# A change to a kernel

A Trainium2 kernel in raw Bass. Each change is traced through the code before it is run; then its result is given, and at the end why.

## The inputs

From the reference program:

~~~python
kernel_name = 'mk_cond_resid_d4_seqx_r4_c06ce8'
~~~

The reference program's inputs, by name, type and shape:

~~~text
x: float32 [32, 256, 256]
cond_1024: float32 [32, 256]
L0_cond_W_z: float32 [256, 256]
L0_cond_U_z: float32 [256, 256]
L0_cond_C_z: float32 [256, 256]
L0_cond_b_z: float32 [256]
L0_cond_W_r: float32 [256, 256]
L0_cond_U_r: float32 [256, 256]
L0_cond_C_r: float32 [256, 256]
L0_cond_b_r: float32 [256]
L0_cond_W: float32 [256, 256]
L0_cond_U: float32 [256, 256]
L0_cond_C: float32 [256, 256]
L0_cond_b: float32 [256]
L1_cond_W: float32 [256, 512]
L1_cond_b: float32 [256]
L1_cond_alpha: float32 [256]
L2_cond_W_f: float32 [256, 256]
L2_cond_b_f: float32 [256]
L2_cond_W_i: float32 [256, 256]
L2_cond_b_i: float32 [256]
L2_cond_W_h: float32 [256, 256]
L2_cond_b_h: float32 [256]
L3_cond_base_up: float32 [256, 256]
L3_cond_base_down: float32 [256, 256]
L3_cond_ln_gamma: float32 [256]
L3_cond_ln_beta: float32 [256]
L3_cond_W1: float32 [256, 256]
L3_cond_bias1: float32 [256]
L3_cond_W2: float32 [256, 8192]
L3_cond_bias2: float32 [8192]
~~~

## The kernel

This version passes the check below.

~~~python
import concourse.bass as bass
from concourse import mybir
from contextlib import ExitStack
B, T, D, R = 32, 256, 256, 8
P = 128
HALVES, SLABS, BLK = 2, 4, 32
SLAB = D // SLABS
SLOT = 4
BODY = 2 * SLOT
T_PAD = T + BODY
GB = 4
GROUPS = B // GB
COLS = 2 * T
EPS, LN_EPS = 1e-8, 1e-5
def build_program(nc, io):
    fp32, bf16 = mybir.dt.float32, mybir.dt.bfloat16
    ALU, ACT = mybir.AluOpType, mybir.ActivationFunctionType
    ctx = ExitStack()
    with ctx:
        def sb(name, shape, dt=fp32):
            return ctx.enter_context(nc.sbuf_tensor(name, shape, dt))
        def pb(name, shape):
            return ctx.enter_context(nc.psum_tensor(name, shape, fp32))
        def sem(name):
            return ctx.enter_context(nc.semaphore(name))
        wx = sb("wx", [P, HALVES, SLABS, 3, SLAB])
        cx = sb("cx", [P, HALVES, SLABS, 3, SLAB])
        urz = sb("urz", [P, HALVES, SLABS, 2, SLAB])
        uh = sb("uh", [P, HALVES, SLABS, SLAB])
        wz1 = sb("wz1", [P, HALVES, SLABS, SLAB])
        wh1 = sb("wh1", [P, HALVES, SLABS, SLAB])
        bias_rows = sb("bias_rows", [P, 4, SLAB])
        cond_f = sb("cond_f", [P, HALVES, B])
        leak = sb("leak", [P, HALVES, B])
        const_row = sb("const_row", [P, 4, SLAB])
        rest1 = sb("rest1", [P, 4, SLAB])
        rest2 = sb("rest2", [P, 4, SLAB])
        const_parts = [sb(f"const_part{n}", [P, 4, SLAB], bf16) for n in range(3)]
        ident = sb("ident", [P, P], bf16)
        x_in = sb("x_in", [P, 2, SLOT, HALVES, B])
        rz = sb("rz", [P, 2, 2, SLAB])
        cand = sb("cand", [P, 2, SLAB])
        h = sb("h", [P, 2, SLAB])
        h_f = sb("h_f", [P, 2, HALVES, B])
        x1_f = sb("x1_f", [P, 2, HALVES, B])
        rh = sb("rh", [P, 2, SLAB])
        rh_f = sb("rh_f", [P, 2, HALVES, B])
        zh = sb("zh", [P, 2, SLAB])
        kept = sb("kept", [P, 2, SLAB])
        moved = sb("moved", [P, 2, SLAB])
        gate = sb("gate", [P, 2, SLAB])
        gate_f = sb("gate_f", [P, 2, HALVES, B])
        gx = sb("gx", [P, 2, HALVES, B])
        leaked = sb("leaked", [P, 2, HALVES, B])
        pre1 = sb("pre1", [P, 2, HALVES, B])
        h1_f = sb("h1_f", [P, 2, HALVES, B])
        x2 = sb("x2", [P, HALVES, B, T])
        wl2 = sb("wl2", [P, HALVES, 3, HALVES, P])
        bl2 = sb("bl2", [P, 3, HALVES])
        wdown = sb("wdown", [P, HALVES, HALVES, P])
        wup = sb("wup", [P, HALVES, HALVES, P])
        w1 = sb("w1", [P, HALVES, HALVES, P])
        bias1 = sb("bias1", [P, HALVES])
        w2 = sb("w2", [P, 2048])
        bias2_f = sb("bias2_f", [P, 2, R, HALVES])
        bias2_b = sb("bias2_b", [P, 2, 512])
        cond_rows = sb("cond_rows", [P, D])
        cond_slab = sb("cond_slab", [P, SLAB])
        gamma = sb("gamma", [P, SLAB])
        beta = sb("beta", [P, SLAB])
        stats = sb("stats", [P, 6])
        mean_var = sb("mean_var", [P, 2])
        var_eps = sb("var_eps", [P, 1])
        std = sb("std", [P, 1])
        rstd = sb("rstd", [P, 1])
        normed = sb("normed", [P, SLAB])
        scaled = sb("scaled", [P, SLAB])
        ada = sb("ada", [P, SLAB])
        ada_f = sb("ada_f", [P, HALVES, B])
        hid_f = sb("hid_f", [P, HALVES, B])
        rank_in = sb("rank_in", [P, 2, HALVES, B, R])
        rank_b = sb("rank_b", [P, 2, 512])
        rank_out = sb("rank_out", [P, 2, GROUPS, D])
        f_t = sb("f_t", [P, 2, COLS])
        i_t = sb("i_t", [P, 2, COLS])
        c_t = sb("c_t", [P, 2, COLS])
        s_t = sb("s_t", [P, COLS])
        rec = sb("rec", [P, 2, COLS])
        fn = sb("fn", [P, COLS])
        fe = sb("fe", [P, COLS])
        ic = sb("ic", [P, 2, COLS])
        ni = sb("ni", [P, 2, COLS])
        wrev = sb("wrev", [P, COLS])
        wn = urz[:].rearrange("p a b c e -> p (a b c e)")[:, 0:2 * COLS].rearrange("p (k c) -> p k c", k=2)
        csum = cx[:].rearrange("p a b c e -> p (a b c e)")[:, 0:2 * COLS].rearrange("p (k c) -> p k c", k=2)
        dec = sb("dec", [P, COLS])
        hid2 = wx[:].rearrange("p a b c e -> p (a b c e)")[:, 0:2 * COLS].rearrange("p (k c) -> p k c", k=2)
        cond_g = sb("cond_g", [P, HALVES, GB])
        x3 = sb("x3", [P, HALVES, GB, T])
        rin_g = sb("rin_g", [P, 2, HALVES, GB, BLK])
        rout_g = sb("rout_g", [P, 2, D])
        u_s = sb("u_s", [P, T])
        v_s = sb("v_s", [P, T])
        mid = w2[:].rearrange("p (q h t) -> p q h t", q=GB, h=HALVES)
        y = sb("y", [P, 2, HALVES, T])
        banks = [pb(f"bank{n}", [P, 512]) for n in range(8)]
        pre_a = banks[0:2]
        pre_g = banks[2:4]
        weights_in = sem("weights_in")
        tail_in = sem("tail_in")
        w2_in = [sem("w2_in0"), sem("w2_in1")]
        ident_zero, ident_done = sem("ident_zero"), sem("ident_done")
        x_loaded = [sem("x_loaded0"), sem("x_loaded1")]
        const_pre, const_row_done, part_done, rest_done = (
            sem("const_pre"), sem("const_row_done"), sem("part_done"), sem("rest_done"))
        first_pre, first_rz, first_cand, first_h, first_hf = (
            sem("first_pre"), sem("first_rz"), sem("first_cand"), sem("first_h"), sem("first_hf"))
        leak_done = sem("leak_done")
        rz_pre, cand_pre, gate_pre = sem("rz_pre"), sem("cand_pre"), sem("gate_pre")
        rz_done, cand_done, gate_done, h1_done = sem("rz_done"), sem("cand_done"), sem("gate_done"), sem("h1_done")
        rh_done, rhf_done, zh_done, kept_done = sem("rh_done"), sem("rhf_done"), sem("zh_done"), sem("kept_done")
        gatef_done, gx_done, pre1_done = sem("gatef_done"), sem("gx_done"), sem("pre1_done")
        moved_done, h_done, hf_done, x1_done = sem("moved_done"), sem("h_done"), sem("hf_done"), sem("x1_done")
        leaked_done, x2_done = sem("leaked_done"), sem("x2_done")
        ln_step, std_done, ada_done, hid_pre, hid_done = (
            sem("ln_step"), sem("std_done"), sem("ada_done"), sem("hid_pre"), sem("hid_done"))
        w2_used, rin_pre, rin_done, rb_pre, rb_done = (
            sem("w2_used"), sem("rin_pre"), sem("rin_done"), sem("rb_pre"), sem("rb_done"))
        scratch_out, rout_in = sem("scratch_out"), sem("rout_in")
        pad_done = sem("pad_done")
        l2_pre, f_done, i_done, c_done = sem("l2_pre"), sem("f_done"), sem("i_done"), sem("c_done")
        s_done, rec_done, fn_done, fe_done, ic_done, ni_done = (
            sem("s_done"), sem("rec_done"), sem("fn_done"), sem("fe_done"), sem("ic_done"), sem("ni_done"))
        wrev_done, wn_done, csum_done, dec_done, hid2_done, x3_done = (
            sem("wrev_done"), sem("wn_done"), sem("csum_done"), sem("dec_done"), sem("hid2_done"), sem("x3_done"))
        stage_done = sem("stage_done")
        u_pre, u_done, mid_pre, mid_done, v_pre, v_done, out_pre, y_done = (
            sem("u_pre"), sem("u_done"), sem("mid_pre"), sem("mid_done"), sem("v_pre"), sem("v_done"),
            sem("out_pre"), sem("y_done"))
        y_stored = [sem("y_stored0"), sem("y_stored1")]
        WEIGHT_LOADS = [(wx, "wx"), (cx, "cx"), (bias_rows, "bias_rows"), (cond_f, "cond_f"), (urz, "urz"),
                        (uh, "uh"), (wz1, "wz1"), (wh1, "wh1"), (leak, "alpha")]
        TAIL_LOADS = [(cond_rows, "cond_rows"), (cond_slab, "cond_slab"), (gamma, "gamma"), (beta, "beta"),
                      (w1, "w1"), (bias1, "bias1"), (bias2_f, "bias2_f"), (bias2_b, "bias2_b"),
                      (wl2, "wl2"), (bl2, "bl2"), (wdown, "wdown"), (wup, "wup")]
        W2_PIECES = 8
        STAGED = 5
        scratch = io["scratch"]
        block = ctx.enter_context(nc.Block())
        @block.sync
        def _(sp):
            for dst, name in WEIGHT_LOADS:
                sp.dma_start(dst[:], io[name]).then_inc(weights_in, 16)
            for s in range(2):
                sp.dma_start(x_in[:, s], io["x"][:, s * SLOT:(s + 1) * SLOT]).then_inc(x_loaded[s], 16)
            for dst, name in TAIL_LOADS:
                sp.dma_start(dst[:], io[name]).then_inc(tail_in, 16)
            with sp.Fori(0, T // BODY) as n:
                for s in range(2):
                    sp.wait_ge(x1_done, n * BODY + (s + 1) * SLOT)
                    sp.dma_start(x_in[:, s], io["x"][:, bass.ds(n * BODY + BODY + s * SLOT, SLOT)]
                                 ).then_inc(x_loaded[s], 16)
            for k in range(W2_PIECES):
                if k >= 2:
                    sp.wait_ge(w2_used, k - 1)
                half = (k % 2) * 1024
                sp.dma_start(w2[:, half:half + 1024].rearrange("p (h n) -> p h n", h=HALVES),
                             io["w2"][:, :, k * 512:(k + 1) * 512]).then_inc(w2_in[k % 2], 16)
            for k in range(W2_PIECES):
                sp.wait_ge(w2_used, W2_PIECES + k - 1)
                half = (k % 2) * 1024
                sp.dma_start(w2[:, half:half + 1024].rearrange("p (h n) -> p h n", h=HALVES),
                             io["w2"][:, :, 4096 + k * 512:4096 + (k + 1) * 512]
                             ).then_inc(w2_in[k % 2], 16)
            sp.wait_ge(rb_done, 2)
            for q in range(SLABS):
                for w in range(2):
                    sp.dma_start(scratch[w, :, 2 * q:2 * q + 2, :].rearrange("b r d -> b (r d)"),
                                 rank_b[32 * q:32 * q + 32, w, :]).then_inc(scratch_out, 16)
            sp.wait_ge(scratch_out, 16 * 2 * SLABS)
            sp.wait_ge(pad_done, 2)
            for q in range(GB):
                for w in range(2):
                    sp.dma_start(rank_out[32 * q:32 * q + R, w],
                                 scratch[w].rearrange("(g q) r d -> q r g d", q=GB)[q]).then_inc(rout_in, 16)
            sp.sem_inc(y_stored[0], 1)
            sp.sem_inc(y_stored[1], 1)
            with sp.Fori(0, GROUPS) as g:
                for q in range(GB):
                    sp.wait_ge(y_done, g * GB + q + 2)
                    sp.dma_start(io["out"][:, :, bass.ds(g * GB + q, 1), :].rearrange("p h o t -> p h (o t)"),
                                 y[:, q % 2]).then_inc(y_stored[q % 2], 16)
            for s in range(2):
                sp.wait_ge(y_stored[s], 16 * B // 2 + 1)
        @block.gpsimd
        def _(pool):
            pool.memset(ident[:], 0.0).then_inc(ident_zero, 1)
            pool.wait_ge(ident_zero, 1)
            pool.affine_select(out=ident[:], in_=ident[:], compare_op=ALU.not_equal, fill=1.0, base=0,
                               pattern=[[-1, P]], channel_multiplier=1).then_inc(ident_done, 1)
            pool.memset(rin_g[:], 0.0).then_inc(pad_done, 1)
            pool.memset(rank_out[:], 0.0).then_inc(pad_done, 1)
            pool.sem_inc(x2_done, 1)
            pool.sem_inc(y_done, 1)
            pool.wait_ge(leak_done, 1)
            pool.tensor_tensor(leaked[:, 0], leak[:], cond_f[:], ALU.mult).then_inc(leaked_done, 1)
            with pool.Fori(0, T // BODY) as n:
                for u in range(BODY):
                    t = n * BODY + u
                    pool.wait_ge(h1_done, t + 2)
                    pool.tensor_tensor(leaked[:, (u + 1) % 2], leak[:], h1_f[:, u % 2],
                                       ALU.mult).then_inc(leaked_done, 1)
                    pool.tensor_tensor(x2[:, :, :, t], x1_f[:, u % 2], h1_f[:, u % 2],
                                       ALU.add).then_inc(x2_done, 1)
            pool.wait_ge(pad_done, 2)
            pool.wait_ge(rin_done, 4)
            pool.wait_ge(rout_in, 16 * 2 * GB)
            with pool.Fori(0, GROUPS) as g:
                pool.wait_ge(y_done, g * GB + 1)
                for w in range(2):
                    pool.tensor_copy(rin_g[:, w, :, :, 0:R], rank_in[:, w, :, bass.ds(g * GB, GB), :]
                                     ).then_inc(stage_done, 1)
                    pool.tensor_copy(rout_g[:, w, :], rank_out[:, w, bass.ds(g, 1), :]
                                     .rearrange("p o d -> p (o d)")).then_inc(stage_done, 1)
                pool.tensor_copy(cond_g[:], cond_f[:, :, bass.ds(g * GB, GB)]).then_inc(stage_done, 1)
                for unit in range(4):
                    k, c = unit % 2, g * 4 + unit
                    pool.wait_ge(c_done, c + 1)
                    pool.tensor_tensor(ic[:, k], i_t[:, k], c_t[:, k], ALU.mult).then_inc(ic_done, 1)
                    pool.wait_ge(rec_done, c + 1)
                    pool.wait_ge(ic_done, c + 1)
                    pool.tensor_tensor(ni[:, k], ic[:, k], rec[:, k], ALU.mult).then_inc(ni_done, 1)
        @block.scalar
        def _(act):
            act.wait_ge(first_pre, 1)
            act.activation(rz[:, 0].rearrange("p a e -> p (a e)"), pre_a[0][:, 0:128],
                           ACT.Sigmoid).then_inc(first_rz, 1)
            act.activation(cand[:, 0], pre_a[0][:, 128:192], ACT.Tanh).then_inc(first_cand, 1)
            with act.Fori(0, T // BODY) as n:
                for u in range(BODY):
                    t, now, nxt = n * BODY + u, u % 2, (u + 1) % 2
                    act.wait_ge(rz_pre, t + 1)
                    act.activation(rz[:, nxt].rearrange("p a e -> p (a e)"), pre_a[nxt][:, 0:128],
                                   ACT.Sigmoid).then_inc(rz_done, 1)
                    act.wait_ge(gate_pre, t + 1)
                    act.activation(gate[:, now], pre_g[now][:, 0:SLAB], ACT.Sigmoid).then_inc(gate_done, 1)
                    act.wait_ge(cand_pre, t + 1)
                    act.activation(cand[:, nxt], pre_a[nxt][:, 128:192], ACT.Tanh).then_inc(cand_done, 1)
                    act.wait_ge(pre1_done, t + 1)
                    act.activation(h1_f[:, now], pre1[:, now], ACT.Tanh).then_inc(h1_done, 1)
            act.wait_ge(ln_step, 3)
            act.activation(std[:], var_eps[:], ACT.Sqrt).then_inc(std_done, 1)
            act.wait_ge(hid_pre, 1)
            for m in range(HALVES):
                act.activation(hid_f[:, m], banks[4][:, m * B:(m + 1) * B], ACT.Gelu,
                               bias=bias1[:, m:m + 1]).then_inc(hid_done, 1)
            with act.Fori(0, GROUPS) as g:
                for unit in range(4):
                    k, c = unit % 2, g * 4 + unit
                    m = unit % 2
                    for mat, (dst, fun, done) in enumerate(
                            ((f_t, ACT.Sigmoid, f_done), (i_t, ACT.Sigmoid, i_done), (c_t, ACT.Identity, c_done))):
                        act.wait_ge(l2_pre, g * 12 + unit * 3 + mat + 1)
                        if mat == 0 and unit >= 2:
                            act.wait_ge(wn_done, c - 1)
                        act.activation(dst[:, k], banks[(unit * 3 + mat) % 4][:], fun,
                                       bias=bl2[:, mat, m:m + 1]).then_inc(done, 1)
                act.wait_ge(u_pre, g + 1)
                act.activation(u_s[:], banks[4][:, 0:T], ACT.Copy).then_inc(u_done, 1)
                for q in range(GB):
                    act.wait_ge(mid_pre, g * GB + q + 1)
                    act.activation(mid[:, q].rearrange("p h t -> p (h t)"), banks[5 + q % 3][:],
                                   ACT.Gelu).then_inc(mid_done, 1)
                act.wait_ge(v_pre, g + 1)
                act.activation(v_s[:], banks[4][:, 0:T], ACT.Copy).then_inc(v_done, 1)
        @block.vector
        def _(dve):
            dve.wait_ge(weights_in, 16 * len(WEIGHT_LOADS))
            dve.tensor_scalar(leak[:], leak[:], -1.0, 1.0, ALU.mult, ALU.add).then_inc(leak_done, 1)
            dve.tensor_copy(h1_f[:, 1], cond_f[:]).then_inc(h1_done, 1)
            dve.wait_ge(const_pre, 1)
            dve.tensor_tensor(const_row[:, 0:3].rearrange("p a e -> p (a e)"), pre_a[0][:, 0:192],
                              bias_rows[:, 0:3].rearrange("p a e -> p (a e)"), ALU.add).then_inc(const_row_done, 1)
            dve.tensor_copy(const_row[:, 3], bias_rows[:, 3]).then_inc(const_row_done, 1)
            dve.wait_ge(const_row_done, 2)
            dve.tensor_copy(const_parts[0][:], const_row[:]).then_inc(part_done, 1)
            dve.wait_ge(part_done, 1)
            dve.tensor_tensor(rest1[:], const_row[:], const_parts[0][:], ALU.subtract).then_inc(rest_done, 1)
            dve.wait_ge(rest_done, 1)
            dve.tensor_copy(const_parts[1][:], rest1[:]).then_inc(part_done, 1)
            dve.wait_ge(part_done, 2)
            dve.tensor_tensor(rest2[:], rest1[:], const_parts[1][:], ALU.subtract).then_inc(rest_done, 1)
            dve.wait_ge(rest_done, 2)
            dve.tensor_copy(const_parts[2][:], rest2[:]).then_inc(part_done, 1)
            dve.wait_ge(first_cand, 1)
            dve.tensor_tensor(h[:, 0], rz[:, 0, 1], cand[:, 0], ALU.mult).then_inc(h_done, 1)
            dve.wait_ge(h_done, 1)
            dve.transpose(h_f[:, 0].rearrange("p h b -> p (h b)"), h[:, 0]).then_inc(hf_done, 1)
            dve.wait_ge(x_loaded[0], 16)
            dve.wait_ge(hf_done, 1)
            dve.tensor_tensor(x1_f[:, 0], x_in[:, 0, 0], h_f[:, 0], ALU.add).then_inc(x1_done, 1)
            with dve.Fori(0, T // BODY) as n:
                for u in range(BODY):
                    t, now, nxt = n * BODY + u, u % 2, (u + 1) % 2
                    slot, at = ((u + 1) // SLOT) % 2, (u + 1) % SLOT
                    dve.wait_ge(rz_done, t + 1)
                    dve.tensor_tensor(rh[:, nxt], rz[:, nxt, 0], h[:, now], ALU.mult).then_inc(rh_done, 1)
                    dve.tensor_tensor(zh[:, nxt], rz[:, nxt, 1], h[:, now], ALU.mult).then_inc(zh_done, 1)
                    dve.wait_ge(rh_done, t + 1)
                    dve.transpose(rh_f[:, nxt].rearrange("p h b -> p (h b)"), rh[:, nxt]).then_inc(rhf_done, 1)
                    dve.wait_ge(zh_done, t + 1)
                    dve.tensor_tensor(kept[:, nxt], h[:, now], zh[:, nxt], ALU.subtract).then_inc(kept_done, 1)
                    dve.wait_ge(gate_done, t + 1)
                    dve.transpose(gate_f[:, now].rearrange("p h b -> p (h b)"), gate[:, now]).then_inc(gatef_done, 1)
                    dve.wait_ge(gatef_done, t + 1)
                    dve.tensor_tensor(gx[:, now], gate_f[:, now], x1_f[:, now], ALU.mult).then_inc(gx_done, 1)
                    dve.wait_ge(cand_done, t + 1)
                    dve.tensor_tensor(moved[:, nxt], rz[:, nxt, 1], cand[:, nxt], ALU.mult).then_inc(moved_done, 1)
                    dve.wait_ge(gx_done, t + 1)
                    dve.wait_ge(leaked_done, t + 1)
                    dve.tensor_tensor(pre1[:, now], gx[:, now], leaked[:, now], ALU.add).then_inc(pre1_done, 1)
                    dve.wait_ge(moved_done, t + 1)
                    dve.wait_ge(kept_done, t + 1)
                    dve.tensor_tensor(h[:, nxt], kept[:, nxt], moved[:, nxt], ALU.add).then_inc(h_done, 1)
                    dve.wait_ge(h_done, t + 2)
                    dve.transpose(h_f[:, nxt].rearrange("p h b -> p (h b)"), h[:, nxt]).then_inc(hf_done, 1)
                    if at == 0:
                        dve.wait_ge(x_loaded[slot], (n + 1 + (1 if slot == 0 else 0)) * 16)
                    dve.wait_ge(x2_done, t + 1)
                    dve.wait_ge(hf_done, t + 2)
                    dve.tensor_tensor(x1_f[:, nxt], x_in[:, slot, at], h_f[:, nxt], ALU.add).then_inc(x1_done, 1)
            dve.wait_ge(tail_in, 16 * len(TAIL_LOADS))
            dve.bn_stats(stats[:], cond_rows[:]).then_inc(ln_step, 1)
            dve.wait_ge(ln_step, 1)
            dve.bn_aggr(mean_var[:], stats[:]).then_inc(ln_step, 1)
            dve.wait_ge(ln_step, 2)
            dve.tensor_scalar(var_eps[:], mean_var[:, 1:2], LN_EPS, None, ALU.add).then_inc(ln_step, 1)
            dve.wait_ge(std_done, 1)
            dve.reciprocal(rstd[:], std[:]).then_inc(ln_step, 1)
            dve.wait_ge(ln_step, 4)
            dve.tensor_scalar(normed[:], cond_slab[:], mean_var[:, 0:1], rstd[:, 0:1],
                              ALU.subtract, ALU.mult).then_inc(ln_step, 1)
            dve.wait_ge(ln_step, 5)
            dve.tensor_tensor(scaled[:], normed[:], gamma[:], ALU.mult).then_inc(ln_step, 1)
            dve.wait_ge(ln_step, 6)
            dve.tensor_tensor(ada[:], scaled[:], beta[:], ALU.add).then_inc(ln_step, 1)
            dve.wait_ge(ln_step, 7)
            dve.transpose(ada_f[:].rearrange("p h b -> p (h b)"), ada[:]).then_inc(ada_done, 1)
            dve.wait_ge(rin_pre, 1)
            for w in range(2):
                for m in range(HALVES):
                    src = banks[w][:].rearrange("p (r m b) -> p m b r", r=R, m=HALVES)[:, m]
                    bias = bias2_f[:, w, :, m].rearrange("p (o r) -> p o r", o=1).broadcast_to([P, B, R])
                    dve.tensor_tensor(rank_in[:, w, m], src, bias, ALU.add).then_inc(rin_done, 1)
            dve.wait_ge(rb_pre, 1)
            for w in range(2):
                dve.tensor_tensor(rank_b[:, w], banks[2 + w][:], bias2_b[:, w], ALU.add).then_inc(rb_done, 1)
            with dve.Fori(0, GROUPS) as g:
                for unit in range(4):
                    k, c, m, hf = unit % 2, g * 4 + unit, unit % 2, unit // 2
                    dve.wait_ge(i_done, c + 1)
                    dve.scalar_tensor_tensor(s_t[:], f_t[:, k], EPS, i_t[:, k],
                                             ALU.add, ALU.add).then_inc(s_done, 1)
                    dve.wait_ge(s_done, c + 1)
                    dve.reciprocal(rec[:, k], s_t[:]).then_inc(rec_done, 1)
                    dve.wait_ge(rec_done, c + 1)
                    dve.tensor_tensor(fn[:], f_t[:, k], rec[:, k], ALU.mult).then_inc(fn_done, 1)
                    dve.wait_ge(fn_done, c + 1)
                    dve.tensor_scalar(fe[:], fn[:], EPS, None, ALU.add).then_inc(fe_done, 1)
                    dve.wait_ge(fe_done, c + 1)
                    for b in range(2):
                        rev = slice(b * T, (b + 1) * T)
                        dve.tensor_tensor_scan(wrev[:, rev][:, ::-1], fe[:, rev][:, ::-1],
                                               fe[:, rev][:, ::-1], 1.0, ALU.mult, ALU.bypass
                                               ).then_inc(wrev_done, 1)
                    if unit == 0:
                        dve.wait_ge(stage_done, (g + 1) * STAGED)
                    for b in range(2):
                        col = slice(b * T, (b + 1) * T)
                        q = 2 * hf + b
                        dve.tensor_tensor_scan(dec[:, col], fe[:, col], fe[:, col],
                                               cond_g[:, m, q:q + 1], ALU.mult, ALU.bypass).then_inc(dec_done, 1)
                    dve.wait_ge(wrev_done, 2 * c + 2)
                    dve.wait_ge(ni_done, c + 1)
                    dve.tensor_tensor(wn[:, k], wrev[:], ni[:, k], ALU.mult).then_inc(wn_done, 1)
                    dve.wait_ge(wn_done, c + 1)
                    for b in range(2):
                        col = slice(b * T, (b + 1) * T)
                        dve.tensor_tensor_scan(csum[:, k, col], wn[:, k, col], wn[:, k, col],
                                               0.0, ALU.add, ALU.bypass).then_inc(csum_done, 1)
                    dve.wait_ge(csum_done, 2 * c + 2)
                    dve.wait_ge(dec_done, 2 * c + 2)
                    dve.tensor_tensor(hid2[:, k], csum[:, k], dec[:], ALU.add).then_inc(hid2_done, 1)
                    dve.wait_ge(hid2_done, c + 1)
                    dve.tensor_tensor(x3[:, m, 2 * hf:2 * hf + 2, :].rearrange("p q t -> p (q t)"),
                                      x2[:, m, bass.ds(g * GB + 2 * hf, 2), :].rearrange("p q t -> p (q t)"),
                                      hid2[:, k], ALU.add).then_inc(x3_done, 1)
                for q in range(GB):
                    dve.wait_ge(out_pre, g * GB + q + 1)
                    dve.wait_ge(y_stored[q % 2], (g * 2 + q // 2) * 16 + 1)
                    dve.scalar_tensor_tensor(y[:, q % 2], x3[:, :, q, :], 2.0,
                                             banks[5 + (GB + q) % 3][:].rearrange("p (h t) -> p h t", h=HALVES),
                                             ALU.mult, ALU.add).then_inc(y_done, 1)
        @block.tensor
        def _(pe):
            def tiles(out, lo, n, stationary, moving, start=False):
                for k in range(HALVES):
                    for j in range(SLABS):
                        mm = pe.matmul(out[32 * j:32 * j + 32, lo:lo + n], stationary[:, k, :], moving(k, j),
                                       start=start and k == 0, stop=k == 1, tile_position=(0, 32 * j),
                                       skip_group_check=True)
                return mm
            def constants(out, lo, n):
                for part in range(3):
                    mm = pe.matmul(out[:, 0:n], ident[:],
                                   const_parts[part][:].rearrange("p a e -> p (a e)")[:, lo:lo + n],
                                   start=part == 0, stop=False, skip_group_check=True)
                return mm
            flat3 = lambda w: (lambda k, j: w[:, k, j].rearrange("p a e -> p (a e)"))
            flat1 = lambda w: (lambda k, j: w[:, k, j])
            pe.wait_ge(weights_in, 16 * len(WEIGHT_LOADS))
            tiles(pre_a[0], 0, 3 * SLAB, cond_f, flat3(cx), start=True).then_inc(const_pre, 1)
            pe.wait_ge(part_done, 3)
            pe.wait_ge(ident_done, 1)
            pe.wait_ge(x_loaded[0], 16)
            constants(pre_a[0], 0, 3 * SLAB)
            tiles(pre_a[0], 0, 3 * SLAB, x_in[:, 0, 0], flat3(wx)).then_inc(first_pre, 1)
            with pe.Fori(0, T // BODY) as n:
                for u in range(BODY):
                    t, now, nxt = n * BODY + u, u % 2, (u + 1) % 2
                    slot, at = ((u + 1) // SLOT) % 2, (u + 1) % SLOT
                    if at == 0:
                        pe.wait_ge(x_loaded[slot], (n + 1 + (1 if slot == 0 else 0)) * 16)
                    constants(pre_a[nxt], 0, 3 * SLAB)
                    tiles(pre_a[nxt], 0, 3 * SLAB, x_in[:, slot, at], flat3(wx))
                    pe.wait_ge(hf_done, t + 1)
                    tiles(pre_a[nxt], 0, 2 * SLAB, h_f[:, now], flat3(urz)).then_inc(rz_pre, 1)
                    constants(pre_g[now], 3 * SLAB, SLAB)
                    pe.wait_ge(x1_done, t + 1)
                    tiles(pre_g[now], 0, SLAB, x1_f[:, now], flat1(wz1))
                    pe.wait_ge(h1_done, t + 1)
                    tiles(pre_g[now], 0, SLAB, h1_f[:, nxt], flat1(wh1)).then_inc(gate_pre, 1)
                    pe.wait_ge(rhf_done, t + 1)
                    tiles(pre_a[nxt], 2 * SLAB, SLAB, rh_f[:, nxt], flat1(uh)).then_inc(cand_pre, 1)
            pe.wait_ge(tail_in, 16 * len(TAIL_LOADS))
            pe.wait_ge(ada_done, 1)
            for m in range(HALVES):
                for k in range(HALVES):
                    mm = pe.matmul(banks[4][:, m * B:(m + 1) * B], w1[:, k, m], ada_f[:, k],
                                   start=k == 0, stop=k == 1)
            mm.then_inc(hid_pre, 1)
            pe.wait_ge(hid_done, 2)
            pe.wait_ge(cand_done, T)
            pe.wait_ge(gate_done, T)
            for piece in range(W2_PIECES):
                pe.wait_ge(w2_in[piece % 2], 16 * (piece // 2 + 1))
                half = (piece % 2) * 1024
                for tile in range(4):
                    at = piece * 4 + tile
                    for k in range(HALVES):
                        col = half + k * 512 + tile * P
                        mm = pe.matmul(banks[at // 16][:, (at % 16) * B:(at % 16 + 1) * B], w2[:, col:col + P],
                                       hid_f[:, k], start=k == 0, stop=k == 1)
                mm.then_inc(w2_used, 1)
                if piece == W2_PIECES - 1:
                    pe.matmul(banks[4][0:32, 64:96], w1[:, 0, 0, 0:32], ada_f[:, 0], start=True,
                              stop=True).then_inc(rin_pre, 1)
            for piece in range(W2_PIECES):
                pe.wait_ge(w2_in[piece % 2], 16 * ((W2_PIECES + piece) // 2 + 1))
                half = (piece % 2) * 1024
                w, q = piece // 4, piece % 4
                for k in range(HALVES):
                    mm = pe.matmul(banks[2 + w][32 * q:32 * q + 32, :], hid_f[:, k],
                                   w2[:, half + k * 512:half + (k + 1) * 512],
                                   start=k == 0, stop=k == 1, tile_position=(0, 32 * q))
                mm.then_inc(w2_used, 1)
            pe.matmul(banks[4][0:32, 64:96], w1[:, 0, 0, 0:32], ada_f[:, 0], start=True,
                      stop=True).then_inc(rb_pre, 1)
            pe.wait_ge(x2_done, T + 1)
            pe.wait_ge(rin_done, 4)
            pe.wait_ge(rb_done, 2)
            with pe.Fori(0, GROUPS) as g:
                for unit in range(4):
                    m, hf = unit % 2, unit // 2
                    for mat in range(3):
                        at = unit * 3 + mat
                        if at >= 4:
                            prev = at - 4
                            pe.wait_ge((f_done, i_done, c_done)[prev % 3], g * 4 + prev // 3 + 1)
                        for k in range(HALVES):
                            mm = pe.matmul(banks[at % 4][:], wl2[:, k, mat, m],
                                           x2[:, k, bass.ds(g * GB + 2 * hf, 2), :].rearrange("p q t -> p (q t)"),
                                           start=k == 0, stop=k == 1)
                        mm.then_inc(l2_pre, 1)
                pe.wait_ge(x3_done, (g + 1) * 4)
                pe.wait_ge(stage_done, (g + 1) * STAGED)
                for k in range(HALVES):
                    for q in range(GB):
                        mm = pe.matmul(banks[4][32 * q:32 * q + 32, 0:T], rin_g[:, 0, k, q], x3[:, k, q],
                                       start=k == 0, stop=k == 1, tile_position=(0, 32 * q))
                mm.then_inc(u_pre, 1)
                def dense(q, bank, weights, moving, w, low, done):
                    for m in range(HALVES):
                        for k in range(HALVES):
                            pe.matmul(banks[bank][:, m * T:(m + 1) * T], weights[:, k, m], moving(k, q),
                                      start=k == 0, stop=False, skip_group_check=True)
                        if m == 0 and q == 0:
                            pe.wait_ge(done, g + 1)
                        mm = pe.matmul(banks[bank][:, m * T:(m + 1) * T],
                                       rout_g[32 * q:32 * q + R, w, m * P:(m + 1) * P],
                                       low[32 * q:32 * q + R, :], start=False, stop=True,
                                       tile_position=(32 * q, 0), skip_group_check=True)
                    return mm
                for q in range(GB):
                    if q == 3:
                        pe.wait_ge(mid_done, g * GB + 1)
                    dense(q, 5 + q % 3, wdown, lambda k, q: x3[:, k, q], 1, u_s, u_done).then_inc(mid_pre, 1)
                pe.wait_ge(mid_done, (g + 1) * GB)
                for k in range(HALVES):
                    for q in range(GB):
                        mm = pe.matmul(banks[4][32 * q:32 * q + 32, 0:T], rin_g[:, 1, k, q], mid[:, q, k],
                                       start=k == 0, stop=k == 1, tile_position=(0, 32 * q))
                mm.then_inc(v_pre, 1)
                for q in range(GB):
                    if q == 3:
                        pe.wait_ge(y_done, g * GB + 2)
                    dense(q, 5 + (GB + q) % 3, wup, lambda k, q: mid[:, q, k], 0, v_s, v_done).then_inc(out_pre, 1)
def _rows(w):
    n = w.shape[1]
    return w.reshape(SLABS, HALVES, BLK, n).transpose(0, 2, 1, 3).reshape(P, HALVES, n)
def _cols(w):
    s = w.shape[:-1]
    w = w.reshape(*s, SLABS, HALVES, BLK)
    n = len(s)
    return w.transpose(*range(n), n + 1, n, n + 2).reshape(*s, HALVES, P)
def _slabs(np, ws):
    return np.stack([_rows(w).reshape(P, HALVES, SLABS, SLAB) for w in ws], axis=3)
def _part(v):
    return v.reshape(SLABS, HALVES, BLK).transpose(0, 2, 1).reshape(P, HALVES)
def kernel(**inputs):
    import numpy as np
    import concourse.bacc as bacc
    from concourse.bass_utils import run_bass_kernel_spmd
    a = {k: np.asarray(v) for k, v in inputs.items()}
    cond = a["cond_1024"]
    slab_rows = lambda v: np.repeat(v.reshape(SLABS, 1, SLAB), B, axis=1).reshape(P, SLAB)
    x = a["x"].reshape(B, T, SLABS, HALVES, BLK).transpose(2, 4, 1, 3, 0).reshape(P, T, HALVES, B)
    x_pad = np.zeros((P, T_PAD, HALVES, B), x.dtype)
    x_pad[:, :T] = x
    w2 = _rows(a["L3_cond_W2"]).reshape(P, HALVES, 4, D, R)
    w2 = _cols(w2.transpose(0, 1, 2, 4, 3))
    w2 = w2[:, :, [2, 1, 0, 3]].reshape(P, HALVES, 4 * R * D)
    b2 = _cols(a["L3_cond_bias2"].reshape(4, D, R).transpose(0, 2, 1))
    host = {
        "x": x_pad,
        "wx": _slabs(np, [a["L0_cond_W_r"], a["L0_cond_W_z"], a["L0_cond_W"]]),
        "cx": _slabs(np, [a["L0_cond_C_r"], a["L0_cond_C_z"], a["L0_cond_C"]]),
        "urz": _slabs(np, [a["L0_cond_U_r"], a["L0_cond_U_z"]]),
        "uh": _slabs(np, [a["L0_cond_U"]])[:, :, :, 0],
        "wz1": _slabs(np, [a["L1_cond_W"][:, D:].T])[:, :, :, 0],
        "wh1": _slabs(np, [a["L1_cond_W"][:, :D].T])[:, :, :, 0],
        "bias_rows": np.stack([slab_rows(a[k]) for k in ("L0_cond_b_r", "L0_cond_b_z", "L0_cond_b", "L1_cond_b")],
                              axis=1),
        "cond_f": _rows(cond.T),
        "alpha": np.repeat(_part(a["L1_cond_alpha"])[:, :, None], B, axis=2),
        "wl2": np.stack([_cols(_rows(a[k].T)) for k in ("L2_cond_W_f", "L2_cond_W_i", "L2_cond_W_h")], axis=2),
        "bl2": np.stack([_part(a[k]) for k in ("L2_cond_b_f", "L2_cond_b_i", "L2_cond_b_h")], axis=1),
        "wdown": _cols(_rows(a["L3_cond_base_down"])),
        "wup": _cols(_rows(a["L3_cond_base_up"].T)),
        "w1": _cols(_rows(a["L3_cond_W1"])),
        "bias1": _part(a["L3_cond_bias1"]),
        "w2": w2,
        "bias2_f": b2[[2, 1]].transpose(3, 0, 1, 2),
        "bias2_b": np.repeat(b2[[0, 3]].reshape(2, SLABS, 1, 512).transpose(1, 2, 0, 3), B, axis=1).reshape(P, 2, 512),
        "cond_rows": np.concatenate([cond] * SLABS, axis=0),
        "cond_slab": cond.reshape(B, SLABS, SLAB).transpose(1, 0, 2).reshape(P, SLAB),
        "gamma": slab_rows(a["L3_cond_ln_gamma"]),
        "beta": slab_rows(a["L3_cond_ln_beta"]),
    }
    nc = bacc.Bacc("TRN2", target_bir_lowering=False, num_devices=1)
    arrays, io = {}, {}
    for name, v in host.items():
        v = np.ascontiguousarray(v)
        arrays[f"in_{name}"] = v
        io[name] = nc.dram_tensor(f"in_{name}", v.shape, mybir.dt.from_np(v.dtype), kind="ExternalInput").ap()
    io["scratch"] = nc.dram_tensor("scratch", (2, B, R, D), mybir.dt.float32, kind="Internal").ap()
    io["out"] = nc.dram_tensor("out_0", (P, HALVES, B, T), mybir.dt.float32, kind="ExternalOutput").ap()
    build_program(nc, io)
    r = run_bass_kernel_spmd(nc, [arrays], core_ids=[0])
    y = r.results[0]["out_0"]
    return y.reshape(SLABS, BLK, HALVES, B, T).transpose(3, 4, 0, 2, 1).reshape(B, T, D)
~~~

## The check

Each version is built for the chip and then run in the instruction-level simulator with its race detector on. The run must end, and the outputs must be finite and agree with the reference within bounds. A version can fail by a data race, a semaphore race, a deadlock, NaN or inf, wrong values, a read of memory that it has not written, or a refusal by the build. The simulator fills memory that was never written with NaN and refuses most reads of bytes that still belong to an earlier tile.

## Change 1, to the kernel above

~~~diff
--- before.py
+++ after.py
@@ -38,16 +38,15 @@
         const_parts = [sb(f"const_part{n}", [P, 4, SLAB], bf16) for n in range(3)]
         ident = sb("ident", [P, P], bf16)
         x_in = sb("x_in", [P, 2, SLOT, HALVES, B])
-        rz = sb("rz", [P, 2, 2, SLAB])
-        cand = sb("cand", [P, 2, SLAB])
-        h = sb("h", [P, 2, SLAB])
+        r_gate = sb("r_gate", [P, 2, SLAB])
+        zero_z = sb("zero_z", [P, 2, SLAB, 2])
+        cand_kept = sb("cand_kept", [P, 2, SLAB, 2])
+        none_h = sb("none_h", [P, 2, SLAB, 2])
         h_f = sb("h_f", [P, 2, HALVES, B])
         x1_f = sb("x1_f", [P, 2, HALVES, B])
         rh = sb("rh", [P, 2, SLAB])
         rh_f = sb("rh_f", [P, 2, HALVES, B])
         zh = sb("zh", [P, 2, SLAB])
-        kept = sb("kept", [P, 2, SLAB])
-        moved = sb("moved", [P, 2, SLAB])
         gate = sb("gate", [P, 2, SLAB])
         gate_f = sb("gate_f", [P, 2, HALVES, B])
         gx = sb("gx", [P, 2, HALVES, B])
@@ -113,14 +112,15 @@
         x_loaded = [sem("x_loaded0"), sem("x_loaded1")]
         const_pre, const_row_done, part_done, rest_done = (
             sem("const_pre"), sem("const_row_done"), sem("part_done"), sem("rest_done"))
-        first_pre, first_rz, first_cand, first_h, first_hf = (
-            sem("first_pre"), sem("first_rz"), sem("first_cand"), sem("first_h"), sem("first_hf"))
+        first_pre, first_z, first_cand = (
+            sem("first_pre"), sem("first_z"), sem("first_cand"))
+        zero_done = sem("zero_done")
         leak_done = sem("leak_done")
         rz_pre, cand_pre, gate_pre = sem("rz_pre"), sem("cand_pre"), sem("gate_pre")
-        rz_done, cand_done, gate_done, h1_done = sem("rz_done"), sem("cand_done"), sem("gate_done"), sem("h1_done")
+        r_done, z_done, cand_done, gate_done, h1_done = sem("r_done"), sem("z_done"), sem("cand_done"), sem("gate_done"), sem("h1_done")
         rh_done, rhf_done, zh_done, kept_done = sem("rh_done"), sem("rhf_done"), sem("zh_done"), sem("kept_done")
         gatef_done, gx_done, pre1_done = sem("gatef_done"), sem("gx_done"), sem("pre1_done")
-        moved_done, h_done, hf_done, x1_done = sem("moved_done"), sem("h_done"), sem("hf_done"), sem("x1_done")
+        h_done, hf_done, x1_done = sem("h_done"), sem("hf_done"), sem("x1_done")
         leaked_done, x2_done = sem("leaked_done"), sem("x2_done")
         ln_step, std_done, ada_done, hid_pre, hid_done = (
             sem("ln_step"), sem("std_done"), sem("ada_done"), sem("hid_pre"), sem("hid_done"))
@@ -233,19 +233,21 @@
         @block.scalar
         def _(act):
             act.wait_ge(first_pre, 1)
-            act.activation(rz[:, 0].rearrange("p a e -> p (a e)"), pre_a[0][:, 0:128],
-                           ACT.Sigmoid).then_inc(first_rz, 1)
-            act.activation(cand[:, 0], pre_a[0][:, 128:192], ACT.Tanh).then_inc(first_cand, 1)
+            act.wait_ge(zero_done, 1)
+            act.activation(zero_z[:, 0, :, 1], pre_a[0][:, SLAB:2 * SLAB], ACT.Sigmoid).then_inc(first_z, 1)
+            act.activation(cand_kept[:, 0, :, 0], pre_a[0][:, 2 * SLAB:3 * SLAB], ACT.Tanh).then_inc(first_cand, 1)
             with act.Fori(0, T // BODY) as n:
                 for u in range(BODY):
                     t, now, nxt = n * BODY + u, u % 2, (u + 1) % 2
                     act.wait_ge(rz_pre, t + 1)
-                    act.activation(rz[:, nxt].rearrange("p a e -> p (a e)"), pre_a[nxt][:, 0:128],
-                                   ACT.Sigmoid).then_inc(rz_done, 1)
+                    act.activation(r_gate[:, nxt], pre_a[nxt][:, 0:SLAB], ACT.Sigmoid).then_inc(r_done, 1)
+                    act.activation(zero_z[:, nxt, :, 1], pre_a[nxt][:, SLAB:2 * SLAB],
+                                   ACT.Sigmoid).then_inc(z_done, 1)
                     act.wait_ge(gate_pre, t + 1)
                     act.activation(gate[:, now], pre_g[now][:, 0:SLAB], ACT.Sigmoid).then_inc(gate_done, 1)
                     act.wait_ge(cand_pre, t + 1)
-                    act.activation(cand[:, nxt], pre_a[nxt][:, 128:192], ACT.Tanh).then_inc(cand_done, 1)
+                    act.activation(cand_kept[:, nxt, :, 0], pre_a[nxt][:, 2 * SLAB:3 * SLAB],
+                                   ACT.Tanh).then_inc(cand_done, 1)
                     act.wait_ge(pre1_done, t + 1)
                     act.activation(h1_f[:, now], pre1[:, now], ACT.Tanh).then_inc(h1_done, 1)
             act.wait_ge(ln_step, 3)
@@ -276,6 +278,7 @@
         @block.vector
         def _(dve):
             dve.wait_ge(weights_in, 16 * len(WEIGHT_LOADS))
+            dve.memset(zero_z[:], 0.0).then_inc(zero_done, 1)
             dve.tensor_scalar(leak[:], leak[:], -1.0, 1.0, ALU.mult, ALU.add).then_inc(leak_done, 1)
             dve.tensor_copy(h1_f[:, 1], cond_f[:]).then_inc(h1_done, 1)
             dve.wait_ge(const_pre, 1)
@@ -293,9 +296,10 @@
             dve.wait_ge(rest_done, 2)
             dve.tensor_copy(const_parts[2][:], rest2[:]).then_inc(part_done, 1)
             dve.wait_ge(first_cand, 1)
-            dve.tensor_tensor(h[:, 0], rz[:, 0, 1], cand[:, 0], ALU.mult).then_inc(h_done, 1)
+            dve.tensor_tensor(none_h[:, 0, :, 1], zero_z[:, 0, :, 1], cand_kept[:, 0, :, 0],
+                              ALU.mult).then_inc(h_done, 1)
             dve.wait_ge(h_done, 1)
-            dve.transpose(h_f[:, 0].rearrange("p h b -> p (h b)"), h[:, 0]).then_inc(hf_done, 1)
+            dve.transpose(h_f[:, 0].rearrange("p h b -> p (h b)"), none_h[:, 0, :, 1]).then_inc(hf_done, 1)
             dve.wait_ge(x_loaded[0], 16)
             dve.wait_ge(hf_done, 1)
             dve.tensor_tensor(x1_f[:, 0], x_in[:, 0, 0], h_f[:, 0], ALU.add).then_inc(x1_done, 1)
@@ -303,27 +307,31 @@
                 for u in range(BODY):
                     t, now, nxt = n * BODY + u, u % 2, (u + 1) % 2
                     slot, at = ((u + 1) // SLOT) % 2, (u + 1) % SLOT
-                    dve.wait_ge(rz_done, t + 1)
-                    dve.tensor_tensor(rh[:, nxt], rz[:, nxt, 0], h[:, now], ALU.mult).then_inc(rh_done, 1)
-                    dve.tensor_tensor(zh[:, nxt], rz[:, nxt, 1], h[:, now], ALU.mult).then_inc(zh_done, 1)
+                    dve.wait_ge(r_done, t + 1)
+                    dve.tensor_tensor(rh[:, nxt], r_gate[:, nxt], none_h[:, now, :, 1], ALU.mult).then_inc(rh_done, 1)
                     dve.wait_ge(rh_done, t + 1)
                     dve.transpose(rh_f[:, nxt].rearrange("p h b -> p (h b)"), rh[:, nxt]).then_inc(rhf_done, 1)
+                    dve.wait_ge(z_done, t + 1)
+                    dve.tensor_tensor(zh[:, nxt], zero_z[:, nxt, :, 1], none_h[:, now, :, 1],
+                                      ALU.mult).then_inc(zh_done, 1)
                     dve.wait_ge(zh_done, t + 1)
-                    dve.tensor_tensor(kept[:, nxt], h[:, now], zh[:, nxt], ALU.subtract).then_inc(kept_done, 1)
+                    dve.tensor_tensor(cand_kept[:, nxt, :, 1], none_h[:, now, :, 1], zh[:, nxt],
+                                      ALU.subtract).then_inc(kept_done, 1)
                     dve.wait_ge(gate_done, t + 1)
                     dve.transpose(gate_f[:, now].rearrange("p h b -> p (h b)"), gate[:, now]).then_inc(gatef_done, 1)
                     dve.wait_ge(gatef_done, t + 1)
                     dve.tensor_tensor(gx[:, now], gate_f[:, now], x1_f[:, now], ALU.mult).then_inc(gx_done, 1)
                     dve.wait_ge(cand_done, t + 1)
-                    dve.tensor_tensor(moved[:, nxt], rz[:, nxt, 1], cand[:, nxt], ALU.mult).then_inc(moved_done, 1)
+                    dve.wait_ge(kept_done, t + 1)
+                    dve.tensor_tensor_scan(none_h[:, nxt].rearrange("p e a -> p (e a)"),
+                                           zero_z[:, nxt].rearrange("p e a -> p (e a)"),
+                                           cand_kept[:, nxt].rearrange("p e a -> p (e a)"),
+                                           0.0, ALU.mult, ALU.add).then_inc(h_done, 1)
                     dve.wait_ge(gx_done, t + 1)
                     dve.wait_ge(leaked_done, t + 1)
                     dve.tensor_tensor(pre1[:, now], gx[:, now], leaked[:, now], ALU.add).then_inc(pre1_done, 1)
-                    dve.wait_ge(moved_done, t + 1)
-                    dve.wait_ge(kept_done, t + 1)
-                    dve.tensor_tensor(h[:, nxt], kept[:, nxt], moved[:, nxt], ALU.add).then_inc(h_done, 1)
                     dve.wait_ge(h_done, t + 2)
-                    dve.transpose(h_f[:, nxt].rearrange("p h b -> p (h b)"), h[:, nxt]).then_inc(hf_done, 1)
+                    dve.transpose(h_f[:, nxt].rearrange("p h b -> p (h b)"), none_h[:, nxt, :, 1]).then_inc(hf_done, 1)
                     if at == 0:
                         dve.wait_ge(x_loaded[slot], (n + 1 + (1 if slot == 0 else 0)) * 16)
                     dve.wait_ge(x2_done, t + 1)
~~~

### Trace

1. The diff in order.
- Allocations: `rz`, `cand`, `h`, `kept`, `moved` go; `r_gate` [P,2,64], `zero_z`, `cand_kept`, `none_h` [P,2,64,2] come.
- Semaphores: `first_rz`, `first_h`, `first_hf`, `rz_done`, `moved_done` go; `first_z`, `zero_done`, `r_done`, `z_done` come.
- ACT prologue: waits `zero_done`, writes z and the candidate at stride 2 from `pre_a[0]`.
- ACT loop: one sigmoid over columns 0:128 becomes two, 0:64 (`r_done`) and 64:128 (`z_done`).
- DVE prologue: memset of `zero_z`; the first h goes to `none_h[:, 0, :, 1]`.
- DVE loop: `rh` waits `r_done`, and `rhf` is issued before the wait on `z_done`; `moved` and the final add become one scan.

2. Space. Per partition, old total: weights, constants and `x_in` 30976; `x2` 65536; `wl2`, `wdown`, `wup`, `w1` 12288; `w2`, `bias2_b`, `cond_rows`, `rank_in`, `rank_b`, `rank_out` 37888; the six double `COLS` tiles 24576; the five single ones 10240; `x3`, `rin_g`, `rout_g`, `u_s`, `v_s`, `y` 18432; eleven 512-byte step tiles 5632; eight 256-byte tiles 2048; the removed set 3072; small ones 236. That is 210924. The change adds 3584 and removes 3072, giving 211436. The Trainium skill's SBUF page gives about 208 KiB usable, so about 1,400 bytes remain, and padding of the few tiny tiles does not use that. Semaphores fall by one.

3. Does the scan compute h? The passing use `..., 1.0, ALU.mult, ALU.bypass` makes a running product, so the state is (in0 op0 state) op1 in1. Flattened, element 2e has in0 = 0 and in1 = cand: state = 0·prev + cand = cand. Element 2e+1 has in0 = z and in1 = kept: state = z·cand + (h − z·h). That is the old `kept + moved`. The starting 0.0 is finite, and every prev is finite, so 0·prev makes no NaN. The values agree.

4. Who writes each new byte before its first read? `zero_z[..., 0]`, both halves, comes from the memset. `zero_z[:, 0, :, 1]` comes from ACT's first sigmoid; `zero_z[:, 1, :, 1]` from t=0. `cand_kept[:, 1]` is filled at t=0 by ACT (lane 0) and DVE (lane 1), and the scan waits `cand_done` and `kept_done` at t+1. `cand_kept[:, 0, :, 1]` is first written at t=1, before the scan of t=1. Of `none_h`, only lane 1 is read, and at t=0 that is the prologue product. No unwritten read.

5. Can ACT's write into `zero_z` meet the memset? ACT holds at `act.wait_ge(zero_done, 1)`. DVE later reads after `first_cand`, which ACT raises after passing that wait, so the memset is ordered with the scan's read through ACT. Closed.

6. Reuse over two slots. At t, ACT rewrites `r_gate[:, nxt]` and `zero_z[:, nxt, :, 1]` after `rz_pre` = t+1, which PE raises after `hf_done` = t+1, raised by DVE at the end of step t−1. The readers of that slot belong to step t−2, and the scan of t−2 was waited on through `h_done`. Middle trip t=100: `hf_done` 101 follows step 99, while the last readers of slot 1 ran in step 98. For t=255 the same distance holds.

7. `cand_kept[:, nxt]` is written by ACT at lane 0 while DVE may be writing lane 1; nothing orders them. The lanes are alternate 4-byte words: `[..., 0]` starts at byte 0 of each pair, `[..., 1]` at byte 4. No byte is shared in SBUF, so no conflict exists in the bytes themselves.

8. `none_h[:, nxt]` is written by the scan after `cand_done` and `kept_done`. Its earlier readers, `rh`, `zh` and `kept` of step t−1, are covered by `rh_done`, `zh_done`, `kept_done` at t, and the transpose of t−2 by `hf_done`. All are on DVE and waited upon. The strided fp32 outputs of ACT and inputs of DVE are SBUF operands at element-aligned addresses.

9. The split sigmoid and PSUM. Previously one instruction read `pre_a[nxt][:, 0:128]` and raised `rz_done`; `rh` waited for it, `rhf` followed, and PE's
`pe.wait_ge(rhf_done, t + 1)` / `tiles(pre_a[nxt], 2 * SLAB, SLAB, rh_f[:, nxt], flat1(uh))`
therefore came after the whole read. Question: does PE's write still come after the z read of the same bank?

10. Run t=0, nxt=1, bank 1. PE raises `rz_pre` = 1. ACT reads bank 1 columns 0:64 (`r_done` = 1), then issues the read of columns 64:128 (`z_done`). DVE passes `r_done` ≥ 1, makes `rh`, waits `rh_done`, transposes and raises `rhf_done` = 1; only afterwards comes `dve.wait_ge(z_done, t + 1)`. PE, with `rhf_done` = 1, writes bank 1 columns 128:192 in all four quadrants. PE's other waits in this step are `hf_done`, `x1_done` and `h1_done` at 1; those come from the prologue. None covers z. `r_done` is raised by the earlier ACT instruction, and its completion says nothing of the later one.

11. Middle trip t=100, nxt=1: PE needs `h1_done` 101, which ACT raised in step 99, and `x1_done` 101, also of step 99. The z read of step 100 is again outside the chain. At t=255, nxt=0, the same holds in bank 0. ACT's own `cand` read waits `cand_pre`, but that orders ACT after PE, not PE after z.

12. Are different columns enough? The banks are [P, 512] fp32, one 2 KiB bank each. The Trainium skill's PSUM page says a TensorE write and a ScalarE read in one bank and quadrant collide even at disjoint columns, and asks for a guard by bank × quadrant. z reads partitions 0 to 127 and PE writes 0 to 127, so every quadrant is shared. In time, `rh` and a transpose stand between, so z may often finish first; that is chance, not an order.

13. Later reuse of the bank: constants of step t+2 follow `rhf_done` = t+2, and DVE passed `z_done` = t+1 before that. Only the write in the same step is loose. Semaphore counts: `h_done` is 1 in the prologue and one per step, so `h_done` ≥ t+2 still matches; there is no cycle, since z needs only `rz_pre`.

14. Weighing: arithmetic, space, initial contents and waits hold. One pair is unordered in every step, ACT's z read of `pre_a[nxt]` against PE's candidate matmul into that bank. The doubt is whether the detector judges by bank or by bytes; the check's care for PSUM banks favours the former. The forecast is a data race as a PSUM bank conflict.

Verdict before the run: it fails with a data race (chance of passing: 24 in 100).

### Result

The version failed with a data race.

~~~text
PsumBankConflict: PSUM bank conflict (core 0): PE WRITE(bank1) and the earlier Activation READ(bank1) both use PSUM bank 1, partitions 0-31, and nothing orders them: the earlier instruction is Activation instruction #4 and engine PE is only synchronized with Activation instructions through #3.
Prior Instruction I-385 : ACT Activation out=[dt.float32@zero_z_set+129:[[256, 128], [2, 64]]] in=[dt.float32@bank1_set+64:[[512, 128], [1, 64]], 0, 1, 0] func=ActivationFunctionType.Sigmoid  update:S[z_done]++1
Current Instruction I-1088 :  PE Matmult wait:S[rhf_done]>=R[PE_tmp_1055] out=[dt.float32@bank1_set+128:[[512, 32], [1, 64]]] in=[dt.float32@uh_set:[[512, 128], [1, 64]], dt.float32@rh_f_set+64:[[128, 128], [1, 32]]] start_tensor_calc=False stop_tensor_calc=False tile_size=(128, 32) tile_position=(0, 0) 
~~~

## Trying a fix

Steps 9 and 10 found this: Activation instruction #4 is the sigmoid that reads `bank1` from column 64 and raises `z_done`; the PE Matmult, released by `rhf_done`, writes the same bank from column 128. Synchronization through #3 stops at the read that raises `r_done`. PE itself must wait for `z_done`.

~~~diff
--- before.py
+++ after.py
@@ -449,4 +449,5 @@
                     pe.wait_ge(h1_done, t + 1)
                     tiles(pre_g[now], 0, SLAB, h1_f[:, nxt], flat1(wh1)).then_inc(gate_pre, 1)
+                    pe.wait_ge(z_done, t + 1)
                     pe.wait_ge(rhf_done, t + 1)
                     tiles(pre_a[nxt], 2 * SLAB, SLAB, rh_f[:, nxt], flat1(uh)).then_inc(cand_pre, 1)
~~~

PE now writes the candidate columns only after both sigmoid reads of that bank. No cycle arises, since z needs only `rz_pre`, raised earlier. The next `z_done` increment needs the next `rz_pre`, which PE issues after this wait, so the count is safe. DVE keeps its early `rh` and transpose. The remaining risk is a fault hidden so far: interleaved unordered writes into `cand_kept`, or the strided transpose and scan. Disjoint words make a race there unlikely. Chance of passing: 86 in 100.

The patched version passed the check.

The run confirms that the missing order was the one between the z read and PE's candidate matmul; the patched version was not run on a chip. The wait cures the fault and keeps both the scan and the early `rh` and transpose. It gives up the overlap of the z read with PE's candidate matmul. "PE itself must wait for `z_done`" is too strong: moving `dve.wait_ge(z_done, t + 1)` ahead of the `rh_f` transpose would order the pair through `rhf_done`.

## Why change 1 failed

The rule is the one that step 12 takes from the Trainium skill's PSUM page: a guard by bank × quadrant, disjoint columns included. Before the change, one activation read both gates' columns and raised `rz_done`. DVE made `rh` only after that, so PE's existing wait covered the whole read.

On a chip, an overlap of the two in time could return wrong data to the z read; whether they overlap is not run.

The trace in hindsight. The forecast was right. Steps 9 to 12 decided it, and they hold. The byte sum of 211436 and the fall of one semaphore recount correctly. Step 3 inferred the scan's general formula from its running-product use; the patched version keeps the same scan and passes, which supports that. The result settles the doubt in step 14: the checker judges this pair by bank and partitions, not by bytes. The interleaved words of step 7 drew no report in the patched version. The trace named no second fault, and the run showed none.

To carry over. When one engine's access to a PSUM bank is split into two instructions with separate semaphores, check that the next access by another engine to the same bank and quadrant is ordered after both, even if it goes to other columns.
